# A change to a kernel

A Trainium2 kernel in raw Bass. Each change is traced through the code before it is run; then its result is given, and at the end why.

## The inputs

From the reference program:

~~~python
kernel_name = 'mk_adaln_d1_jaxref_r8_56bee1'
~~~

The reference program's inputs, by name, type and shape:

~~~text
L0_attn_x: float32 [1, 2048, 256]
L0_attn_q_w: float32 [256, 256]
L0_attn_k_w: float32 [256, 256]
L0_attn_v_w: float32 [256, 256]
L0_attn_g_w: float32 [256, 256]
L0_attn_out_w: float32 [256, 256]
L0_attn_fc1_w: float32 [256, 1024]
L0_attn_fc1_b: float32 [1024]
L0_attn_fc2_w: float32 [1024, 256]
L0_attn_fc2_b: float32 [256]
L0_attn_retn_norm_w: float32 [256]
L0_attn_final_norm_w: float32 [256]
L0_ffn_gate_w: float32 [16, 256]
L0_ffn_expert_gate_up: float32 [16, 352, 256]
L0_ffn_expert_down: float32 [16, 256, 176]
L0_ffn_shared_gate_up: float32 [1408, 256]
L0_ffn_shared_down: float32 [256, 704]
L0_ffn_shared_gate_vec: float32 [1, 256]
L0_c: float32 [1, 256]
L0_wmod: float32 [256, 1536]
~~~

## The kernel

This version passes the check below. Parts that the changes do not touch are left out, as marked.

~~~python
from contextlib import ExitStack
from dataclasses import dataclass
import numpy as np
import concourse.bass as bass
from concourse import mybir
F32 = mybir.dt.float32
F32R = mybir.dt.float32r
ALU = mybir.AluOpType
ACT = mybir.ActivationFunctionType
AX = mybir.AxisListType
P = 128
N = 2048
E = 256
KB = E // P
NT = N // P
H = 16
DH = E // H
PAIRS = H // 2
STRIP = 32
F = 1024
FB = F // P
NX = 16
NR = NX + 1
TOPK = 4
I = 176
IT = I - P
GU = 2 * I
SI = 704
SBLOCKS = 6
# ... lines 30 to 32 left out
ETILES = N * TOPK // P + NX
EUSED = ETILES - 1
ROW = E + 4
# ... lines 36 to 38 left out
G = 512
NG = N // G
TPG = G // P
EARLY = NT - TPG - 2
RESULT_QUEUES = 4
# ... lines 44 to 61 left out
    same = (np.arange(P)[:, None] // DH == np.arange(H)[None, :] % (H // 2)).astype(f32)
# ... lines 63 to 80 left out
def per(count, t):
    return t * count + count
RING1 = 4
@dataclass
class Stage:
    sync: object
    gpsimd: object
    scalar: object
    vector: object
    tensor: object
    done: dict
    ahead: object = None
    rows: object = None
# ... lines 94 to 101 left out
def build(nc, io, out):
    ctx = ExitStack()
    dram = {n: nc.dram_tensor(n, shape, F32, kind="Internal").ap() for n, shape in (
        ("dispatched", (EMPTY + RESULT_QUEUES * P, ROW)), ("results", (N * TOPK + (4 + NX) * P, E)), ("x3_rows", (N, E)), ("x4_rows", (N, E)))}
    with ctx:
        scopes = [ctx]
        home = {}
# ... lines 109 to 114 left out
        def sem(name):
            phase_sems.append(nc.alloc_semaphore(name))
# ... lines 117 to 123 left out
        def wait(eng, s, value):
            if isinstance(value, int) and value <= 0:
                return
            eng.wait_ge(s, value)
        bank = [ctx.enter_context(nc.psum_tensor(f"bank{b}", [P, 512], F32)) for b in range(8)]
        ident = sb("ident", [P, P])
        neghalf, eps = sb("neghalf", [P, H]), sb("eps", [P, H])
        gb = sb("gb", [P, E])
        weights = sb("weights", [P, TOPK, NT])
        tile_expert = sb("tile_expert", [P, ETILES], mybir.dt.int32)
        tile_row = sb("tile_row", [P, ETILES], mybir.dt.int32)
        s_filled = nc.alloc_semaphore("filled")
        s_down = nc.alloc_semaphore("down_in")
        late = ctx.enter_context(ExitStack())
        with ExitStack() as routed:
            with ExitStack() as attended:
# ... lines 140 to 145 left out
                place = [nc.sbuf_base + 31 & ~31]
# ... lines 147 to 149 left out
                def at(name, shape, dt=F32):
                    offset = place[0]
                    place[0] = offset + 4 * int(np.prod(shape[1:])) + 31 & ~31
                    return nc.alloc_sbuf_tensor_at(name, shape, dt, offset=offset)
# ... lines 154 to 157 left out
                rows = sb("rows", [P, NT, ROW], side="right")
# ... lines 159 to 161 left out
                logits = sb("logits", [P, NT, NR], side="right")
# ... lines 163 to 195 left out
            place = [home["modb"]]
# ... lines 197 to 200 left out
            wgu = [put("wgu_hi", [P, KB, NX, GU], F32R)]
            assert place[0] >= home["x2T_hi"]
            last = forward.rows(NT - TPG)
            shared = shared_and_dispatch(nc, io, put, sem, wait, alone, bank, gb, weights, tile_expert, tile_row, h3T, rows, logits,
# ... lines 205 to 209 left out
            experts = experts_and_combine(nc, io, sem, wait, alone, bank, ident, gb, weights, tile_expert, tile_row, wgu, rows, dram,
                                          s_down, out, home, shared.done)
            with nc.Block() as block:
                @block.sync
                def _(sp):
                    shared.sync(sp)
                    experts.sync(sp)
                @block.gpsimd
                def _(pool):
                    shared.gpsimd(pool)
# ... lines 220 to 234 stand in the diff
    causal = sb("causal", [P, P])
    parity = sb("parity", [P, 2])
    smask = sb("smask", [P, H, DH + 1])
# ... lines 238 to 257 left out
    hT = [sb(f"hT_{n}", [P, 2, KB, P], F32R) for n in ("hi", "lo")]
# ... lines 259 to 261 left out
    sg = sb("sg", [P, 2, E])
# ... lines 263 to 276 left out
    S = {n: sem("s_" + n) for n in names}
    x_tiles = io["L0_attn_x"].rearrange("a (t p) e -> (a t) p e", p=P)
    def pipeline(eng, body):
        for t in range(NT):
            body(t, t % 2, lambda lag, t=t: t - lag >= 0)
        body(NT, NT % 2, lambda lag: lag >= 1)
# ... lines 283 to 324 left out
        def load_table(dst, name, landed="tables"):
# ... lines 326 to 333 left out
        for table in TABLES:
# ... lines 335 to 412 left out
        def body(t, p, live):
            q = 1 - p
            if t > 3:
                high_weights(t - 1)
            if live(3): square_o(t - 3, q)
            if live(2): evacuate_q(t - 2, p)
            if t == 2:
                act.wait_ge(S["tables"], ALL_TABLES)
            if live(2): evacuate_k(t - 2, p)
            if live(1): split_hT(t - 1, q)
            if live(0): square_h(t, p)
            if live(5): scale_x2(t - 5, q)
            if live(4): square_x2(t - 4, p)
            if live(5): split_x2T(t - 5, q)
            if isinstance(t, int) and t == 1:
                keep_mod(1)
            if live(1): gate(t - 1, q)
            if live(0): scale_h(t, p)
            if live(2): evacuate_oT(t - 2, p)
            if live(3): split_yT(t - 3, q)
            if live(1): value(t - 1, q)
            if 1 <= t <= 3:
                high_weights(t - 1)
# ... lines 436 to 509 left out
        def body(t, p, live):
            q = 1 - p
            if live(0): rstd_x(t, p)
            if live(5): rms_x2(t - 5, q)
            if live(3): mean_o(t - 3, q)
            if live(0): square_mean(t, p)
            if live(3): rms_o(t - 3, q)
            if live(0): rms_h(t, p)
            if live(3): scale_o(t - 3, q)
            if live(4): square_mean2(t - 4, p)
            if live(1): rope_add(t - 1, q)
# ... lines 521 to 543 left out
        def step(name, ins):
            count[name] = count.get(name, 0) + 1
            ins.then_inc(S[name], 1)
            dve.wait_ge(S[name], count[name])
# ... lines 548 to 737 left out
    def tensor(pe, mlp):
# ... lines 739 to 766 left out
        def transpose_h(t, p):
            pe.wait_ge(S["hr"], per(1, t))
            for k in range(KB):
                tr = nc.tensor.transpose(b_hT[:, k * P:k * P + P], hr[:, p, k * P:k * P + P], ident[:, :])
            tr.then_inc(S["hT_ps"], 1)
# ... lines 772 to 809 left out
        def project_vg(t, p):
            wait(pe, S["m1"], per(1, t - 1))
            for k in range(KB):
                mm = product3(b_vg[:, :], [a[:, p, k, :] for a in hT], [w[:, k, 512:1024] for w in wq], k == 0, k == KB - 1)
            mm.then_inc(S["vg_ps"], 1)
        def attend(t, p):
            for pair in ((2, 1), (0, 3)):
                pe.wait_ge(S[f"m{pair[0]}"], per(1, t))
                pe.wait_ge(S[f"m{pair[1]}"], per(1, t))
                for c in range(KB):
                    for row in pair:
                        for e in range(2):
                            h = 8 * c + 2 * row + e
                            strip = STRIP * (h % 4)
                            mm = nc.tensor.matmul(b_o[strip:strip + STRIP, (h // 4) * P:(h // 4) * P + P], vpad[:, p, h, :],
                                                  probs[:, 4 * row + 2 * c + e, :], start=False, stop=(pair[0] == 0 and c == 1), skip_group_check=True)
            mm.then_inc(S["o_ps"], 1)
        def transpose_y(t, p):
            pe.wait_ge(S["y"], per(1, t))
            for k in range(KB):
                tr = nc.tensor.transpose(b_yT[:, k * P:k * P + P], y[:, p, k * P:k * P + P], ident[:, :])
            tr.then_inc(S["yT_ps"], 1)
        def state_update(t, p):
            for a in range(2):
                mm = nc.tensor.matmul(b_st[:, a * 8 * (DH + 1):(a + 1) * 8 * (DH + 1)],
# ... lines 835 to 838 left out
        def body(t, p, live):
# ... lines 840 to 894 left out
    return Stage(sync, gpsimd, scalar, vector, tensor, S)
@dataclass
class Ahead:
    load_spare: object = None
    empty_rows: object = None
    gate_bias: object = None
    add_bias: object = None
    gate_x2: object = None
    residual: object = None
    gelu: object = None
# ... lines 905 to 910 stand in the diff
    RING = RING1
    h3 = early[:, 0:TPG * E].rearrange("p (t e) -> p t e", e=E)
    versus = early[:, TPG * E:(TPG + 2) * E].rearrange("p (t e x) -> p t e x", t=2, x=NX)
    STAGE = 10
    stage = rows[:, STAGE:NT, :].rearrange("p t c -> p (t c)")[:, 0:2 * KB * GU].rearrange("p (c k n) -> p c k n", c=2, k=KB)
    names = """st_in0 st_in1 w_hi w_lo zeros spare_in fill gab xb b1in b2in wr_in x_in0 x_in1 x_in2 x_in3 res1 res f_ps act a_hi a_lo fc2 x3
        st6 mv ve rstd xn h3 tr_ps h32 hi lo lg_ps lg versus ahead order chosen start before
        x3_out row_out0 row_out1 row_out2 row_out3 tab_in""".split()
    S = {n: sem("m_" + n) for n in names}
    x3_tiles = dram["x3_rows"].rearrange("(t p) e -> t p e", p=P)
    x_tiles = io["L0_attn_x"].rearrange("a (t p) e -> (a t) p e", p=P)
    hidden = [bank[n] for n in (7, 5)]
    outs = [[bank[3], bank[0]], [bank[1], bank[4]]]
    b_tr, b_lg = bank[2], bank[6]
    SKEW = 2
    TAIL = FB - TPG
    SCH = 2 * SI // GU
    ahead = Ahead()
    R = normalised_rows(nc, sem, wait, alone, neghalf, ident, modb, h_all, near, early, h3T, rows, logits, order, chosen, before_tile,
                        ebefore, x3_tiles, outs, b_tr, b_lg, 0, S)
    def chunk(n):
        cols = slice(n * GU, n * GU + GU)
        return stage[:, n % 2, :, :], [w[:, :, cols] for w in wsg]
    def sync(sp):
        def load_x(g, i):
            wait(sp, S["res"], (g - 1) * TPG + i + 1)
            sp.dma_start(xt[:, i, :], x_tiles[g * TPG + i, :, :]).then_inc(S[f"x_in{i}"], 16)
        def load_shared(n):
            wait(sp, S["w_lo"], n - 1)
            sp.dma_start(stage[:, n % 2, :, :], io["shared_gu"].rearrange("(k p) n -> p k n", p=P)[:, :, n * GU:n * GU + GU]).then_inc(S[f"st_in{n % 2}"], 16)
# ... lines 941 to 992 left out
    ahead.load_spare, ahead.empty_rows, ahead.gate_bias = load_spare, empty_rows, gate_bias
    ahead.add_bias, ahead.gate_x2, ahead.residual = lambda i: add_bias(0, i), lambda i: gate_x2(0, i), lambda i: residual(0, i)
# ... lines 995 to 1016 left out
    ahead.gelu = lambda b: gelu(0, b)
    def scalar(act):
        for g in range(1, NG):
            for b in range(FB):
                gelu(g, b)
                if g == 1 and b < SCH:
                    st, dst = chunk(b)
                    act.wait_ge(S[f"st_in{b % 2}"], (b // 2 + 1) * 16)
                    nc.scalar.copy(dst[0], st).then_inc(S["w_hi"], 1)
                if b >= TAIL:
                    R.evacuate(g - 1, b - TAIL)
    def split(g, b):
        dve, n = nc.vector, g * FB + b
        dve.wait_ge(S["a_hi"], n + 1)
        nc.vector.tensor_tensor(a1[1][:, b % RING, :], act1[:, b % 2, :], a1[0][:, b % RING, :].bitcast(F32), ALU.subtract).then_inc(S["a_lo"], 1)
    ahead.split = lambda b: split(0, b)
# ... lines 1033 to 1041 left out
                    nc.vector.tensor_tensor(dst[1], st, dst[0].bitcast(F32), ALU.subtract).then_inc(S["w_lo"], 1)
# ... lines 1043 to 1080 left out
    def second_product(g, b):
        pe, n = nc.tensor, g * FB + b
        pe.wait_ge(S["a_lo"], n + 1)
        if n == 0:
            pe.wait_ge(before["m3"], NT)
            pe.wait_ge(before["state"], NT)
        elif n == FB:
            pe.wait_ge(before["oT"], NT)
            pe.wait_ge(before["yT_lo"], NT)
        if b == 0:
            wait(pe, S["x3"], (g - 1) * TPG)
        for i in range(TPG):
            dst = outs[g % 2][i // 2][:, (i % 2) * E:(i % 2) * E + E]
            cols = slice(i * P, i * P + P)
            for j, (an, wn) in enumerate(((0, 0), (0, 1), (1, 0))):
                mm = nc.tensor.matmul(dst, a1[an][:, b % RING, cols], wf2[wn][:, b, :],
                                      start=(b == 0 and j == 0 and i % 2 == 0), stop=(b == FB - 1 and j == 2), skip_group_check=True)
        mm.then_inc(S["fc2"], 1)
    ahead.first_product, ahead.second_product = lambda b: first_product(0, b), lambda b: second_product(0, b)
    def tensor(pe):
        for g in range(1, NG):
            for b in range(FB):
                first_product(g, b)
                if b >= SKEW:
                    second_product(g, b - SKEW)
                else:
                    second_product(g - 1, FB - SKEW + b)
                if b == 0 and g >= 2:
                    R.route(g - 2, TPG - 1)
                if g == 1 and b == TAIL:
                    pe.wait_ge(before["x2_lo"], NT)
                    pe.wait_ge(before["x2"], NT)
                    pe.wait_ge(S["wr_in"], 16)
                if b > TAIL:
                    R.route(g - 1, b - TAIL - 1)
                if b >= TAIL:
                    R.transpose_h3(g - 1, b - TAIL)
        for b in range(FB - SKEW, FB):
            second_product(NG - 1, b)
        R.route(NG - 2, TPG - 1)
# ... lines 1121 to 1146 left out
    sp, pool, act, dve, pe = nc.sync, nc.gpsimd, nc.scalar, nc.vector, nc.tensor
    later = first > 0
    S = S if S else {n: sem("n_" + n) for n in ROW_STEPS}
# ... lines 1150 to 1208 left out
        two = slice(t, t + 2)
# ... lines 1210 to 1217 left out
        two = slice(t, t + 2)
# ... lines 1219 to 1225 left out
            nc.vector.tensor_tensor(before_tile[:, t + n + 1, :], before_tile[:, t + n, :], chosen[:, t + n, :], ALU.add).then_inc(S["before"], 1)
# ... lines 1227 to 1241 left out
def shared_and_dispatch(nc, io, sb, sem, wait, alone, bank, gb, weights, tile_expert, tile_row, h3T, rows, logits,
                        order, chosen, before_tile, ebefore, wsg, wgu, dram, s_filled, s_down, home, last):
    INT = mybir.dt.int32
    NB, LAST = SBLOCKS, SBLOCKS - 1
    HALF = NT // 2
    bank = [bank[n] for n in (0, 3, 5, 7, 1, 4, 2, 6)]
    LG = NG - 1
    RING, SKEW = 3, 2
    wsd = [sb(f"wsd_{n}", [P, NB, E], F32R) for n in ("hi", "lo")]
    hid = sb("hid", [P, 2, G])
# ... lines 1252 to 1255 left out
    wda = [nc.alloc_sbuf_tensor_at(f"wda_{n}", [P, NX, E], F32R, offset=home[f"h3T_{n}"]) for n in ("hi", "lo")]
    x4, sh = sb("s_x4", [P, TPG, E]), sb("sh", [P, 2, E])
    sgate = sb("sgate", [P, NT])
    later, ones = sh[:, 0, 0:P], sh[:, 0, P:2 * P]
    ROUTE = 2 * NX + ETILES + NT * NX
    table = sb("table", [P, ROUTE + 2 + ETILES])
# ... lines 1262 to 1270 left out
    counted, begun, starts, position, lane = sb("counted", [P, 4]), sb("begun", [P, 4]), sb("starts", [P, 2]), sb("position", [P, 2]), sb("lane", [P, 2, 2])
# ... lines 1272 to 1278 left out
    S = {n: sem("r_" + n) for n in names}
    s_sent = [sem(f"r_sent{t}") for t in range(NT)]
    gate_b, up_b, b_rank, b_count = bank[0:2], bank[2:4], bank[6], bank[7]
    outs = [bank[4:6], bank[6:8]]
# ... lines 1283 to 1288 left out
    def chunk(n):
        b = 2 * n
        return (io["shared_d"][b * P:(b + 2) * P, :].rearrange("(b p) n -> p b n", p=P),
                wsd_raw[:, b:b + 2, :], [w[:, b:b + 2, :] for w in wsd])
# ... lines 1293 to 1349 left out
        for dst, name in ((later, "t_later"), (table, "t_route"), (dest, "t_dest"), (unfilled, "t_unfilled")):
# ... lines 1351 to 1359 left out
    def store_last(sp):
# ... lines 1361 to 1363 left out
    def gpsimd(pool):
# ... lines 1365 to 1368 left out
        def low_down(n):
            _, st, dst = chunk(n)
# ... lines 1371 to 1409 left out
        done = 2 * TOPK
        number(0, near2)
        number(0, far2)
        send(0, near2, done + 1, TOPK + 1)
        send(0, far2, done + 2, TOPK + 1)
        for k in range(1, TOPK):
            number(k, near2)
            send(k, near2, done + 2 * k + 1, TOPK + k + 1)
            number(k, far2)
# ... lines 1419 to 1425 stand in the diff
        def exponentials():
            act.wait_ge(S["ez"], 1)
            nc.scalar.activation(ez[:, :, :], ez[:, :, :], ACT.Exp).then_inc(S["exps"], 1)
            nc.scalar.activation(sgate[:, :], logits[:, :, NX], ACT.Exp, scale=-1.0).then_inc(S["exps"], 1)
        def high_down(n):
            _, st, dst = chunk(n)
            split(st, dst, S[f"down_in{n}"], 16)
        def silu(g, b):
            n, m = g * NB + b, P if b < LAST else HROWS
            act.wait_ge(S["g_ps"], n + 1)
            wait(act, S["a_lo"], n - 1)
            nc.scalar.activation(hid[P - m:P, b % 2, :], gate_b[b % 2][0:m, :], ACT.Silu).then_inc(S["act"], 1)
        def high(g, b):
            n, m = g * NB + b, P if b < LAST else HROWS
            act.wait_ge(S["hid"], n + 1)
            wait(act, S["fc2"], n - 2)
            nc.scalar.copy(a1[0][0:m, b % RING, :], hid[0:m, b % 2, :]).then_inc(S["a_hi"], 1)
# ... lines 1443 to 1453 left out
        high(0, 2)
        high_down(2)
# ... lines 1456 to 1461 stand in the diff
                for n in pieces(g, b):
                    if n >= DOWN + NX // 2 - 2:
# ... lines 1464 to 1470 stand in the diff
        done = [0]
        def chain(ins):
            done[0] += 1
            ins.then_inc(S["chain"], 1)
            dve.wait_ge(S["chain"], done[0])
        def flat(x):
            return x[:, :, :].rearrange("p t e -> p (t e)")
        def ascending(lo, hi):
            span = slice(lo * NX, hi * NX)
            chain(nc.vector.tensor_tensor_scan(flat(order)[:, span], same_row[:, span], flat(chosen)[:, span], 0.0, ALU.mult, ALU.add))
            chain(nc.vector.tensor_tensor(order[:, lo:hi, :], order[:, lo:hi, :], chosen[:, lo:hi, :], ALU.mult))
        def rank_early():
# ... lines 1483 to 1485 left out
            nc.vector.tensor_tensor(early_slots[:, :, :], ranked, region.unsqueeze(1).broadcast_to([P, EARLY, NX]), ALU.add).then_inc(S["first"], 1)
# ... lines 1487 to 1493 left out
        def slots(k, late):
            tiles = slice(EARLY, NT) if late else slice(0, EARLY)
# ... lines 1496 to 1498 left out
            nc.vector.tensor_copy(slot[:, k, tiles], slot32[:, k, tiles]).then_inc(S["slots"], 1)
# ... lines 1500 to 1516 left out
            nc.vector.tensor_scalar(tile_expert[0:1, :], b_count[0:1, 0:ETILES], NX - 1.0, None, ALU.min).then_inc(S["tiles"], 1)
            chain(nc.vector.scalar_tensor_tensor(which[:, :], b_count[0:1, ETILES:2 * ETILES], 0.0, empty_row, ALU.is_ge, ALU.mult))
            nc.vector.scalar_tensor_tensor(tile_row[0:1, :], b_count[0:1, ETILES:2 * ETILES], float(EMPTY), which[:, :], ALU.add, ALU.add).then_inc(S["tiles"], 1)
        def less_best():
            chain(nc.vector.tensor_reduce(best[:, :], logits[:, :, 0:NX], AX.X, ALU.max))
            nc.vector.tensor_tensor(ez[:, :, :], logits[:, :, 0:NX], best[:, :].unsqueeze(2).broadcast_to([P, NT, NX]), ALU.subtract).then_inc(S["ez"], 1)
# ... lines 1523 to 1529 left out
        def share():
            chain(nc.vector.tensor_reduce(wsum[:, :], weights[:, :, :].rearrange("p k t -> p t k"), AX.X, ALU.add))
            chain(nc.vector.reciprocal(wrec[:, :], wsum[:, :]))
            nc.vector.tensor_tensor(weights[:, :, :], weights[:, :, :], wrec[:, :].unsqueeze(1).broadcast_to([P, TOPK, NT]), ALU.mult).then_inc(S["weighed"], 1)
        def product(g, b):
            n = g * NB + b
            dve.wait_ge(S["act"], n + 1)
            if b < LAST:
                dve.wait_ge(S["u_ps"], g * LAST + b + 1)
                nc.vector.tensor_tensor(hid[:, b % 2, :], hid[:, b % 2, :], up_b[b % 2][:, :], ALU.mult).then_inc(S["hid"], 1)
            else:
                nc.vector.tensor_tensor(hid[0:HROWS, b % 2, :], hid[HROWS:P, b % 2, :], gate_b[b % 2][HROWS:P, :], ALU.mult).then_inc(S["hid"], 1)
        def low_hidden(g, b):
            n = g * NB + b
            dve.wait_ge(S["a_hi"], n + 1)
            wait(dve, S["fc2"], n - 2)
            if b < LAST:
                nc.vector.tensor_tensor(a1[1][:, b % RING, :], hid[:, b % 2, :], a1[0][:, b % RING, :].bitcast(F32), ALU.subtract).then_inc(S["a_lo"], 1)
            else:
                nc.vector.tensor_tensor(a1[0][HROWS:P, b % RING, :], hid[0:HROWS, b % 2, :], a1[0][0:HROWS, b % RING, :].bitcast(F32),
# ... lines 1550 to 1559 stand in the diff
        def hidden(g, b):
            product(g, b)
            low_hidden(g, b)
# ... lines 1563 to 1620 left out
        def body(g, q):
            if g == 0:
                first_blocks()
            for b in range(3 if g == 0 else 0, NB):
# ... lines 1625 to 1639 stand in the diff
            nc.tensor.matmul(b_rank[:, 0:width], ones[:, :], before_tile[:, cols, :], start=True, stop=False)
            nc.tensor.matmul(b_rank[:, 0:width], later[:, :], chosen[:, cols, :], start=False, stop=True).then_inc(S["rank_ps"], 1)
# ... lines 1642 to 1645 left out
        def count():
            pe.wait_ge(last.S["before"], 2 + TPG)
            for c, t in enumerate((0, HALF, 1, HALF + 1)):
# ... lines 1649 to 1656 left out
        def tiles_in_order():
            pe.wait_ge(S["marks"], 4)
            for n in range(2):
                for c in range(2):
                    mm = nc.tensor.matmul(b_count[0:1, n * ETILES:(n + 1) * ETILES], lane[:, c, n:n + 1], marks[:, c, :], start=(c == 0), stop=(c == 1))
            mm.then_inc(S["tiles_ps"], 1)
        def first_product(g, b):
            n = g * NB + b
            cols = bass.ds(g * G, G)
            for part, dst, done in ((0, gate_b, "g_ps"), (SFULL * P, up_b, "u_ps")):
# ... lines 1667 to 1670 left out
                for k in range(KB):
                    for i, (wn, xn_) in enumerate(((0, 0), (0, 1), (1, 0))):
                        mm = nc.tensor.matmul(dst[b % 2][:, :], wsg[wn][:, k, start:start + P], h3T[xn_][:, k, cols],
                                              start=(k == 0 and i == 0), stop=(k == KB - 1 and i == 2))
                mm.then_inc(S[done], 1)
        def second_product(g, b, q):
            n = g * NB + b
            if isinstance(g, int) and g == 0:
                pe.wait_ge(S["wd_lo"], b // 2 + 1)
            pe.wait_ge(S["a_lo"], n + 1)
            if g == 0 and b == 0:
                pe.wait_ge(last.S["x3"], TPG)
            if b == 0:
                wait(pe, S["sh"], (g - 1) * TPG)
                if isinstance(g, int) and g == 1:
                    pe.wait_ge(S["tiles"], 2)
            for i in range(TPG):
                dst = outs[q][i // 2][:, (i % 2) * E:(i % 2) * E + E]
                for an, wn in ((0, 0), (0, 1), (1, 0)) if b < LAST else ((0, 0), (0, 1)):
                    mm = nc.tensor.matmul(dst, a1[an][:, b % RING, i * P:i * P + P], wsd[wn][:, b, :],
                                          start=(b == 0 and an + wn == 0 and i % 2 == 0), stop=(b == LAST and wn == 1), skip_group_check=True)
            mm.then_inc(S["fc2"], 1)
# ... lines 1693 to 1708 left out
        second_product(0, 2, 0)
# ... lines 1710 to 1712 left out
        second_product(0, 3, 0)
        starts_before()
        def body(g, q):
            for b in range(NB if g else 0):
# ... lines 1717 to 1730 stand in the diff
    bank = [bank[n] for n in (0, 3, 5, 7, 1, 4, 2, 6)]
    XR, YR = 16, RESULT_QUEUES
    TROWS = P // 2
    place = [0]
    def at(name, shape, dt=F32):
        offset = place[0] + 31 & ~31
# ... lines 1737 to 1753 stand in the diff
    CR = 4
    s_ys, s_x4, s_out = [[sem(f"c_{n}{c}") for c in range(CR)] for n in ("ys", "x4", "out")]
    s_sum, s_gated, s_total, s_half = sem("c_sum"), sem("c_gated"), sem("c_total"), sem("c_half")
    ys = nc.alloc_sbuf_tensor_at("ys", [P, CR, TOPK, E], F32, offset=home["rows"])
    x4t = nc.alloc_sbuf_tensor_at("x4t", [P, CR, E], F32, offset=home["stage"])
    total = nc.alloc_sbuf_tensor_at("total", [P, CR, E], F32, offset=home["s_x4"])
    x4_tiles = dram["x4_rows"].rearrange("(t p) e -> t p e", p=P)
    res_tiles = dram["results"][0:N * TOPK, :].rearrange("(t p k) e -> t p k e", k=TOPK, p=P)
    out_tiles = out.rearrange("a (t p) e -> (a t) p e", p=P)
    t_bank, gu_bank, hT_bank, y_bank = bank[0:2], bank[2:4], bank[4:6], bank[6:8]
# ... lines 1764 to 1769 stand in the diff
    def sent_in_all(r):
        return (EUSED - r + YR - 1) // YR * 16
# ... lines 1772 to 1775 left out
    def token_tile(step, first):
        return (step - first) // FRESH if step >= first and (step - first) % FRESH == 0 else None
# ... lines 1778 to 1785 stand in the diff
        for t in range(STEPS):
            body(t, t % XR, lambda lag, t=t: 0 <= t - lag < EUSED)
    LOADED, SUMMED, GATED, ADDED, STORED = WHOLE + XR, WHOLE + 10, WHOLE + 15, WHOLE + 16, WHOLE + 18
    LATE = NT - CR
    def results_sent(eng, t):
        for i in range(YR):
# ... lines 1792 to 1799 stand in the diff
            results_sent(sp, t)
            if t < NT - 1:
                sp.dma_start(ys[:, c, :, :], res_tiles[t, :, :, :]).then_inc(s_ys[c], 16)
# ... lines 1803 to 1820 stand in the diff
        pipeline(body)
        for t in range(token_tiles(LOADED), NT):
            load_results(t, t % CR)
# ... lines 1824 to 1829 stand in the diff
            pool.indirect_dma_start(out=dram["results"], out_offset=bass.IndirectOffsetOnAxis(ap=xe[r][:, E:E + 1].bitcast(INT), axis=0),
                                    in_=yb[:, r % YR, :], in_offset=None).then_inc(s_sent[r % YR], 16)
        def apply_gate(t, c):
            pool.wait_ge(s_sum, per(TOPK, t))
            nc.gpsimd.tensor_tensor(ys[:, c, 0, :], ys[:, c, 0, :], gb[:, :], ALU.mult).then_inc(s_gated, 1)
        def add_rest(t, c):
# ... lines 1836 to 1838 left out
            nc.gpsimd.tensor_tensor(total[:, c, :], ys[:, c, 0, :], x4t[:, c, :], ALU.add).then_inc(s_total, 1)
        def body(j, r, live):
            for f in finished(j):
                send(f, f % XR)
            t = token_tile(j, GATED)
            if t is not None and t < LATE:
                apply_gate(t, t % CR)
            t = token_tile(j, ADDED)
            if t is not None and t < LATE:
                add_rest(t, t % CR)
        pipeline(body)
        for t in range(NT):
            if token_tiles(GATED) <= t < LATE:
                apply_gate(t, t % CR)
            if token_tiles(ADDED) <= t < LATE:
# ... lines 1854 to 1859 stand in the diff
                act.wait_ge(s_down, 16)
                act.wait_ge(before["fc2"], SBLOCKS * NG)
# ... lines 1862 to 1871 stand in the diff
            nc.scalar.activation(sg[:, p, :], gu_bank[p][:, 0:I], ACT.Silu).then_inc(S["sg"], 1)
        def high_h(j, p, q):
            act.wait_ge(S["hT_ps"], per(1, j))
            wait(act, S["y_ps"], per(1, j - 4))
            nc.scalar.copy(hT[0][:, q, :], hT_bank[p][:, 0:2 * P]).then_inc(S["h_hi"], 1)
        def result(j, r):
            act.wait_ge(S["y_ps"], per(1, j))
            wait(act, s_sent[r % YR], sent(j - YR, r))
            nc.scalar.copy(yb[:, r % YR, :], y_bank[r % 2][:, 0:E]).then_inc(S["y"], 1)
        def store(t, c):
# ... lines 1882 to 1895 stand in the diff
        pipeline(body)
        for t in range(token_tiles(STORED), NT):
# ... lines 1898 to 1904 left out
    def vector(dve):
        def low_w(n):
# ... lines 1907 to 1918 stand in the diff
            twice = hx[:, p, P:2 * P].rearrange("p (n c) -> p n c", n=2)[:, :, 0:IT]
            nc.vector.tensor_tensor(twice, sg[:, p, P:I].unsqueeze(1).broadcast_to([P, 2, IT]),
                                    gu_bank[p][:, I + P:GU].unsqueeze(1).broadcast_to([P, 2, IT]), ALU.mult).then_inc(S["hx"], 1)
        def low_h(j, p, q):
            dve.wait_ge(S["h_hi"], per(1, j))
            nc.vector.tensor_tensor(hT[1][:, q, :], hT_bank[p][:, 0:2 * P], hT[0][:, q, :].bitcast(F32), ALU.subtract).then_inc(S["h_lo"], 1)
        def combine(t, c, k):
            if k == 2 and t == NT - 1:
                dve.wait_ge(s_half, 16)
            if k == 0:
                dve.wait_ge(s_ys[c], t_count(t, c))
                nc.vector.tensor_scalar(ys[:, c, 0, :], ys[:, c, 0, :], weights[:, 0, bass.ds(t, 1)], None, ALU.mult).then_inc(s_sum, 1)
                return
            dve.wait_ge(s_sum, per(TOPK, t) - TOPK + k)
            nc.vector.scalar_tensor_tensor(ys[:, c, 0, :], ys[:, c, k, :], weights[:, k, bass.ds(t, 1)], ys[:, c, 0, :], ALU.mult, ALU.add).then_inc(s_sum, 1)
        def finish(t, c):
# ... lines 1935 to 1937 left out
            nc.vector.tensor_tensor(ys[:, c, 0, :], ys[:, c, 0, :], gb[:, :], ALU.mult).then_inc(s_gated, 1)
            dve.wait_ge(s_gated, per(1, t))
            dve.wait_ge(s_x4[c], t_count(t, c))
# ... lines 1941 to 1952 stand in the diff
                    combine(t, t % CR, k)
                    if k == TOPK - 1 and t >= LATE:
                        finish(t, t % CR)
        pipeline(body)
        for t in range(NT):
            for k in range(TOPK):
                if t >= token_tiles(SUMMED + k):
# ... lines 1960 to 2022 stand in the diff
    import concourse.bacc as _bacc
    from concourse.bass_utils import run_bass_kernel_spmd as _run
# ... lines 2025 to 2033 left out
    gu, down = np.transpose(inputs["L0_ffn_shared_gate_up"]), np.transpose(inputs["L0_ffn_shared_down"])
# ... lines 2035 to 2041 left out
    io = {n: nc.dram_tensor(n, a.shape, mybir.dt.from_np(a.dtype), kind="ExternalInput").ap() for n, a in arrays.items()}
# ... lines 2043 to 2046 left out
~~~

## The check

Each version is built for the chip and then run in the instruction-level simulator with its race detector on. The run must end, and the outputs must be finite and agree with the reference within bounds. A version can fail by a data race, a semaphore race, a deadlock, NaN or inf, wrong values, a read of memory that it has not written, or a refusal by the build. The simulator fills memory that was never written with NaN and refuses most reads of bytes that still belong to an earlier tile.

## Change 1, to the kernel above

~~~diff
--- before.py
+++ after.py
@@ -220,15 +220,15 @@
                     experts.gpsimd(pool)
                 @block.scalar
                 def _(act):
-                    shared.scalar(act)
+                    shared.scalar(act, experts.ahead)
                     experts.scalar(act)
                 @block.vector
                 def _(dve):
-                    shared.vector(dve)
+                    shared.vector(dve, experts.ahead)
                     experts.vector(dve)
                 @block.tensor
                 def _(pe):
-                    shared.tensor(pe)
+                    shared.tensor(pe, experts.ahead)
                     experts.tensor(pe)
 def attention(nc, io, sb, sem, wait, alone, bank, ident, neghalf, eps, modb, gb, h_all, x2T, wf1, wf2, wmod, w2_32):
     norm = sb("norm", [P, NT, H])
@@ -905,6 +905,9 @@
     split: object = None
     first_product: object = None
     second_product: object = None
+    high_x: object = None
+    low_x: object = None
+    step: object = None
 def mlp(nc, io, sem, wait, alone, bank, ident, neghalf, modb, h_all, x2T, wf1, wf2, act1, a1, near, early, h3T,
         rows, logits, order, chosen, before_tile, ebefore, wsg, dram, s_filled, before):
     b1, b2, wr, xt, res, (st6, mv, ve, rstd), xn, hT32, fill, spare = near
@@ -1419,7 +1422,7 @@
             send(k, far2, done + 2 * k + 2, TOPK + k + 1)
         for t in range(NT):
             pool.wait_ge(s_sent[t], 16 * TOPK)
-    def scalar(act):
+    def scalar(act, experts):
         def split(st, dst, landed, count):
             act.wait_ge(landed, count)
             nc.scalar.copy(dst[0], st).then_inc(S["w_hi"], 1)
@@ -1456,6 +1459,8 @@
         def body(g, q):
             for b in range(3 if g == 0 else 0, NB):
                 silu(g, b)
+                if g == LG and b == LAST:
+                    experts.high_x(0)
                 high(g, b)
                 if g == 0 and b == NB - 1:
                     exponentials()
@@ -1464,7 +1469,20 @@
                         act.wait_ge(S["g_ps"], NB * NG)
                     split(*piece(n))
         groups(body)
-    def vector(dve):
+    def scale_shared(g, i, q):
+        dve, t, p = nc.vector, g * TPG + i, i % 2
+        dve.wait_ge(S["fc2"], per(NB, g))
+        wait(dve, S["x4"], per(1, t - 2))
+        nc.vector.scalar_tensor_tensor(sh[:, p, :], outs[q][i // 2][:, (i % 2) * E:(i % 2) * E + E], sgate[:, bass.ds(t, 1)],
+                                       gb[:, :], ALU.mult, ALU.mult).then_inc(S["sh"], 1)
+    def add_last(i):
+        pool, t, p = nc.gpsimd, LG * TPG + i, i % 2
+        pool.wait_ge(S["sh"], per(1, t))
+        pool.wait_ge(S[f"x_in{i}"], LG * 16 + 16)
+        nc.gpsimd.tensor_tensor(x4[:, i, :], sh[:, p, :], x4[:, i, :], ALU.add).then_inc(S["x4"], 1)
+    def scale_last(i):
+        scale_shared(LG, i, LG % 2)
+    def vector(dve, experts):
         def low(st, dst, n):
             dve.wait_ge(S["w_hi"], n + 1)
             nc.vector.tensor_tensor(dst[1], st, dst[0].bitcast(F32), ALU.subtract).then_inc(S["w_lo"], 1)
@@ -1550,10 +1568,7 @@
                                         ALU.subtract).then_inc(S["a_lo"], 1)
         def add_shared(g, i, q):
             t, p = g * TPG + i, i % 2
-            dve.wait_ge(S["fc2"], per(NB, g))
-            wait(dve, S["x4"], per(1, t - 2))
-            nc.vector.scalar_tensor_tensor(sh[:, p, :], outs[q][i // 2][:, (i % 2) * E:(i % 2) * E + E], sgate[:, bass.ds(t, 1)],
-                                           gb[:, :], ALU.mult, ALU.mult).then_inc(S["sh"], 1)
+            scale_shared(g, i, q)
             dve.wait_ge(S["sh"], per(1, t))
             dve.wait_ge(S[f"x_in{i}"], g * 16 + 16)
             nc.vector.tensor_tensor(x4[:, i, :], sh[:, p, :], x4[:, i, :], ALU.add).then_inc(S["x4"], 1)
@@ -1625,15 +1640,16 @@
                 if b == SKEW and g > 0:
                     for i in range(TPG):
                         add_shared(g - 1, i, 1 - q)
-                hidden(g, b)
+                product(g, b)
+                if g == LG and b == LAST:
+                    experts.low_x(0)
+                low_hidden(g, b)
                 route(g, b)
                 for n in pieces(g, b):
                     st, dst, _, _ = piece(n)
                     low(st, dst, n)
         groups(body)
-        for i in range(TPG):
-            add_shared(NG - 1, i, (NG - 1) % 2)
-    def tensor(pe):
+    def tensor(pe, experts):
         def ranks(tiles):
             width = len(tiles) * NX
             cols = slice(tiles[0], tiles[-1] + 1)
@@ -1717,14 +1733,17 @@
                 first_product(g, b)
                 if g == 1 and b == 0:
                     tiles_in_order()
+                if g == LG and b == LAST:
+                    experts.step(0)
                 if b >= SKEW:
                     second_product(g, b - SKEW, q)
                 else:
                     second_product(g - 1, NB - SKEW + b, 1 - q)
         groups(body)
-        for b in range(NB - SKEW, NB):
-            second_product(NG - 1, b, (NG - 1) % 2)
-    done = dict(S, store_last=store_last, wda=wda, pieces=NX + NX // 2)
+        second_product(LG, LAST - 1, LG % 2)
+        experts.step(1)
+        second_product(LG, LAST, LG % 2)
+    done = dict(S, store_last=store_last, wda=wda, pieces=NX + NX // 2, scale_last=scale_last, add_last=add_last)
     return Stage(sync, gpsimd, scalar, vector, tensor, done)
 def experts_and_combine(nc, io, sem, wait, alone, bank, ident, gb, weights, tile_expert, tile_row, wgu, rows, dram, s_down, out, home, before):
     INT = mybir.dt.int32
@@ -1737,17 +1756,23 @@
         place[0] = offset + 4 * int(np.prod(shape[1:]))
         return nc.alloc_sbuf_tensor_at(name, shape, dt, offset=offset)
     wda = before["wda"]
+    FIRST = 4
+    place[0] = home["table"]
+    xe = [at(f"xe{r}", [P, ROW]) for r in range(FIRST - 1)]
+    assert place[0] <= home["counted"]
+    xe.append(nc.alloc_sbuf_tensor_at("xe_first", [P, ROW], F32, offset=home["logits"]))
     place[0] = home["wsg_lo"]
-    xe = [at(f"xe{r}", [P, ROW]) for r in range(XR)]
+    xe += [at(f"xe{r}", [P, ROW]) for r in range(FIRST, XR)]
     xT = [at(f"xT_{n}", [P, 2, KB, P], F32R) for n in ("hi", "lo")]
     place[0] = home["hid"]
     wdt = at("wdt", [P, NX, E], F32R)
     place[0] = home["ebefore"]
     sg, hx = at("e_sg", [P, 2, I]), at("hx", [P, 2, 2 * P])
+    assert place[0] <= home["logits"]
     place[0] = home["wsd_hi"]
     hT = [at(f"e_hT_{n}", [P, 4, 2 * P], F32R) for n in ("hi", "lo")]
     yb = at("yb", [P, YR, E])
-    names = "w_hi w_lo zero xT_ps x_hi x_lo gu_ps sg hx hT_ps h_hi h_lo y_ps y".split()
+    names = "w_hi w_lo w_lo2 zero xT_ps x_hi x_lo gu_ps sg hx hT_ps h_hi h_lo y_ps y".split()
     S = {n: sem("e_" + n) for n in names}
     s_in = [sem(f"e_in{r}") for r in range(XR)]
     s_sent = [sem(f"e_sent{r}") for r in range(YR)]
@@ -1764,6 +1789,8 @@
     dispatched = dram["dispatched"]
     NCH = 4
     LAG = 4
+    EASY = 3
+    ahead = Ahead()
     def chunk(n):
         c = slice(4 * n, 4 * n + 4)
         return rows[:, c, 0:E], wdt[:, c, :]
@@ -1778,8 +1805,10 @@
     def token_tiles(first):
         return (STEPS - 1 - first) // FRESH + 1
     def finished(step):
+        if step <= LAG + 1:
+            return [0, 1] if step == LAG + 1 else []
         if step < EUSED - 1:
-            return [step - LAG] if step >= LAG else []
+            return [step - LAG]
         return [EUSED - 1 - LAG, EUSED - LAG] if step == EUSED - 1 else [step - LAG + 1]
     STEPS = EUSED + LAG - 1
     def pipeline(body):
@@ -1792,8 +1821,8 @@
             last = t * FRESH + WHOLE - 1 - i
             eng.wait_ge(s_sent[last % YR], sent(last, last))
     def sync(sp):
-        sp.wait_ge(before["g_ps"], SBLOCKS * NG)
         sp.wait_ge(before["tiles"], 2)
+        sp.wait_ge(before["weighed"], 1)
         def load_results(t, c):
             wait(sp, s_total, t - CR + 1)
             sp.dma_start(x4t[:, c, :], x4_tiles[t, :, :]).then_inc(s_x4[c], 16)
@@ -1803,18 +1832,21 @@
             else:
                 sp.dma_start(ys[:, c, 0:2, :], res_tiles[t, :, 0:2, :]).then_inc(s_ys[c], 16)
         def body(j, r, live):
+            if j == 2:
+                sp.dma_start(rows[:, :, 0:E], io["expert_rest"]).then_inc(s_down, 16)
+            if j == FIRST:
+                sp.wait_ge(before["g_ps"], SBLOCKS * NG)
             if live(0):
                 wait(sp, s_sent[r % YR], sent(j - XR, r))
                 row = sp.value_load(tile_row[0:1, bass.ds(j, 1)], min_val=0, max_val=EMPTY + (YR - 1) * P)
                 sp.dma_start(xe[r][:, 0:E + 1], dispatched[bass.ds(row, P), 0:E + 1]).then_inc(s_in[r], 16)
-            if j == 3:
-                sp.dma_start(rows[:, :, 0:E], io["expert_rest"]).then_inc(s_down, 16)
             if j == 7:
                 before["store_last"](sp)
             if j == LOADED - 1:
                 for i in range(TPG):
                     sp.wait_ge(before[f"x4_out{i}"], 16 * NG)
-                sp.wait_ge(S["w_lo"], NCH)
+                sp.wait_ge(S["w_lo"], EASY)
+                sp.wait_ge(S["w_lo2"], NCH - EASY)
             t = token_tile(j, LOADED)
             if t is not None:
                 load_results(t, t % CR)
@@ -1824,6 +1856,14 @@
     def gpsimd(pool):
         pool.wait_ge(before["weighed"], 1)
         nc.gpsimd.memset(hx[:, :, :], 0.0).then_inc(S["zero"], 1)
+        for i in range(TPG):
+            before["add_last"](i)
+        pool.wait_ge(before["x4"], NT)
+        for n in range(EASY, NCH):
+            pool.wait_ge(S["w_hi"], n + 1)
+            st, dst = chunk(n)
+            nc.gpsimd.tensor_tensor(dst[TROWS:P], st[TROWS:P], dst[TROWS:P].bitcast(F32), ALU.subtract).then_inc(S["w_lo2"], 1)
+        pool.wait_ge(S["w_lo2"], NCH - EASY)
         def send(j, r):
             pool.wait_ge(S["y"], per(1, j))
             alone(pool)
@@ -1854,6 +1894,17 @@
                 add_rest(t, t % CR)
         for r in range(YR):
             pool.wait_ge(s_sent[r], sent_in_all(r))
+    def high_x(j, p):
+        act = nc.scalar
+        act.wait_ge(S["xT_ps"], per(1, j))
+        wait(act, S["gu_ps"], per(1, j - 2))
+        nc.scalar.copy(xT[0][:, p, :, :], t_bank[p][:, 0:E]).then_inc(S["x_hi"], 1)
+    def low_x(j, p):
+        dve = nc.vector
+        dve.wait_ge(S["x_hi"], per(1, j))
+        nc.vector.tensor_tensor(xT[1][:, p, :, :].rearrange("p k s -> p (k s)"), t_bank[p][:, 0:E],
+                                xT[0][:, p, :, :].bitcast(F32).rearrange("p k s -> p (k s)"), ALU.subtract).then_inc(S["x_lo"], 1)
+    ahead.high_x, ahead.low_x = lambda j: high_x(j, j % 2), lambda j: low_x(j, j % 2)
     def scalar(act):
         def high_w(n):
             if n == 0:
@@ -1862,10 +1913,6 @@
             st, dst = chunk(n)
             nc.scalar.copy(dst, st).then_inc(S["w_hi"], 1)
         act.wait_ge(before["weighed"], 1)
-        def high_x(j, p):
-            act.wait_ge(S["xT_ps"], per(1, j))
-            wait(act, S["gu_ps"], per(1, j - 2))
-            nc.scalar.copy(xT[0][:, p, :, :], t_bank[p][:, 0:E]).then_inc(S["x_hi"], 1)
         def silu(j, p):
             act.wait_ge(S["gu_ps"], per(1, j))
             wait(act, S["hx"], per(1, j - 2))
@@ -1882,14 +1929,13 @@
             act.wait_ge(s_total, t + 1)
             act.dma_start(out_tiles[t, :, :], total[:, c, :]).then_inc(s_out[c], 16)
         def body(j, r, live):
-            if live(0): high_x(j, r % 2)
+            if live(0) and j > 0: high_x(j, r % 2)
             if live(1): silu(j - 1, (r - 1) % 2)
             if live(2): high_h(j - 2, r % 2, (r - 2) % 4)
             for f in finished(j):
                 result(f, f % XR)
-            if j in (2, 3):
-                high_w(2 * j - 4)
-                high_w(2 * j - 3)
+            if 1 <= j <= NCH:
+                high_w(j - 1)
             t = token_tile(j, STORED)
             if t is not None:
                 store(t, t % CR)
@@ -1907,12 +1953,9 @@
             dve.wait_ge(S["w_hi"], n + 1)
             st, dst = chunk(n)
             nc.vector.tensor_tensor(dst[TROWS:P], st[TROWS:P], dst[TROWS:P].bitcast(F32), ALU.subtract).then_inc(S["w_lo"], 1)
-        dve.wait_ge(S["zero"], 1)
-        def low_x(j, p):
-            dve.wait_ge(S["x_hi"], per(1, j))
-            nc.vector.tensor_tensor(xT[1][:, p, :, :].rearrange("p k s -> p (k s)"), t_bank[p][:, 0:E],
-                                    xT[0][:, p, :, :].bitcast(F32).rearrange("p k s -> p (k s)"), ALU.subtract).then_inc(S["x_lo"], 1)
         def product(j, p):
+            if j == 0:
+                dve.wait_ge(S["zero"], 1)
             dve.wait_ge(S["sg"], per(1, j))
             wait(dve, S["hT_ps"], per(1, j - 2))
             nc.vector.tensor_tensor(hx[:, p, 0:P], sg[:, p, 0:P], gu_bank[p][:, I:I + P], ALU.mult)
@@ -1941,12 +1984,14 @@
             wait(dve, s_out[c], t_count(t, c) - 16)
             nc.vector.tensor_tensor(total[:, c, :], ys[:, c, 0, :], x4t[:, c, :], ALU.add).then_inc(s_total, 1)
         def body(j, r, live):
-            if live(0): low_x(j, r % 2)
+            if live(0) and j > 0: low_x(j, r % 2)
             if live(1): product(j - 1, (r - 1) % 2)
             if live(2): low_h(j - 2, r % 2, (r - 2) % 4)
-            if j in (2, 3):
-                low_w(2 * j - 4)
-                low_w(2 * j - 3)
+            if 1 <= j <= 2:
+                before["scale_last"](2 * j - 2)
+                before["scale_last"](2 * j - 1)
+            if 2 <= j < 2 + EASY:
+                low_w(j - 2)
             for k in range(TOPK):
                 t = token_tile(j, SUMMED + k)
                 if t is not None:
@@ -1960,63 +2005,70 @@
                     combine(t, t % CR, k)
                     if k == TOPK - 1 and t >= LATE:
                         finish(t, t % CR)
+    pe = nc.tensor
+    def transpose_x(j, r):
+        if j == 0:
+            pe.wait_ge(before["tiles"], 2)
+        if j < 2:
+            pe.wait_ge(before["act"], SBLOCKS * NG - 1 + j)
+            pe.wait_ge(before["hid"], SBLOCKS * NG - 1 + j)
+        pe.wait_ge(s_in[r], (j - r) * (16 // XR) + 16)
+        wait(pe, S["x_lo"], per(1, j - 2))
+        for k in range(KB):
+            tr = nc.tensor.transpose(t_bank[r % 2][:, k * P:k * P + P], xe[r][:, k * P:k * P + P], ident[:, :])
+        tr.then_inc(S["xT_ps"], 1)
+    expert_reg = [nc.tensor.alloc_register(f"expert{r}") for r in range(XR)]
+    def load_expert(j, r):
+        nc.tensor.reg_load(expert_reg[r], tile_expert[0:1, bass.ds(j, 1)])
+    def expert(r):
+        return nc.s_assert_within(nc.tensor.snap(expert_reg[r]), 0, NX - 1, skip_runtime_bounds_check_because="tile_expert is computed as at most NX - 1")
+    def gate_up(j, p, e):
+        pe.wait_ge(S["x_lo"], per(1, j))
+        wait(pe, S["hx"], per(1, j - 2))
+        for k in range(KB):
+            for i, (xn_, wn) in enumerate(((0, 0), (0, 1), (1, 0))):
+                mm = nc.tensor.matmul(gu_bank[p][:, 0:GU], xT[xn_][:, p, k, :], wgu[wn][:, k, e, :],
+                                      start=(k == 0 and i == 0), stop=(k == KB - 1 and i == 2))
+        mm.then_inc(S["gu_ps"], 1)
+    def transpose_h(j, p):
+        if j == 0:
+            pe.wait_ge(before["sh"], NT - TPG)
+        pe.wait_ge(S["hx"], per(1, j))
+        wait(pe, S["h_lo"], per(1, j - 2))
+        for k in range(2):
+            tr = nc.tensor.transpose(hT_bank[p][:, k * P:k * P + P], hx[:, p, k * P:k * P + P], ident[:, :])
+        tr.then_inc(S["hT_ps"], 1)
+    def down(j, r, e):
+        p = r % 2
+        pe.wait_ge(S["h_lo"], per(1, j))
+        wait(pe, S["y"], per(1, j - 2))
+        for i, (hn, wn) in enumerate(((0, 0), (0, 1), (1, 0))):
+            nc.tensor.matmul(y_bank[p][:, 0:E], hT[hn][:, r % 4, 0:P], wda[wn][:, e, :], start=(i == 0), stop=False)
+        for hn in range(2):
+            mm = nc.tensor.matmul(y_bank[p][:, 0:E], hT[hn][:, r % 4, P:2 * P], wdt[:, e, :], start=False, stop=(hn == 1))
+        mm.then_inc(S["y_ps"], 1)
+    def step(j, r, live):
+        if live(0): load_expert(j, r)
+        if live(0): transpose_x(j, r)
+        if live(1): gate_up(j - 1, (r - 1) % 2, expert((r - 1) % XR))
+        if j == LAG + 1:
+            pe.wait_ge(S["w_lo"], EASY)
+            pe.wait_ge(S["w_lo2"], NCH - EASY)
+            pe.wait_ge(before["w_lo"], before["pieces"])
+            pe.wait_ge(before["sh"], NT)
+        for n, f in enumerate(finished(j)):
+            if n == 0:
+                down(f, f % XR, expert(f % XR))
+        if live(2): transpose_h(j - 2, r % 2)
+        for f in finished(j)[1:]:
+            down(f, f % XR, expert(f % XR))
+    def one_step(t):
+        step(t, t % XR, lambda lag: 0 <= t - lag < EUSED)
+    ahead.step = one_step
     def tensor(pe):
-        pe.wait_ge(before["tiles"], 2)
-        def transpose_x(j, r):
-            if j < 2:
-                pe.wait_ge(before["act"], SBLOCKS * NG - 1 + j)
-                pe.wait_ge(before["hid"], SBLOCKS * NG - 1 + j)
-            pe.wait_ge(s_in[r], (j - r) * (16 // XR) + 16)
-            wait(pe, S["x_lo"], per(1, j - 2))
-            for k in range(KB):
-                tr = nc.tensor.transpose(t_bank[r % 2][:, k * P:k * P + P], xe[r][:, k * P:k * P + P], ident[:, :])
-            tr.then_inc(S["xT_ps"], 1)
-        expert_reg = [nc.tensor.alloc_register(f"expert{r}") for r in range(XR)]
-        def load_expert(j, r):
-            nc.tensor.reg_load(expert_reg[r], tile_expert[0:1, bass.ds(j, 1)])
-        def expert(r):
-            return nc.s_assert_within(nc.tensor.snap(expert_reg[r]), 0, NX - 1, skip_runtime_bounds_check_because="tile_expert is computed as at most NX - 1")
-        def gate_up(j, p, e):
-            pe.wait_ge(S["x_lo"], per(1, j))
-            wait(pe, S["hx"], per(1, j - 2))
-            for k in range(KB):
-                for i, (xn_, wn) in enumerate(((0, 0), (0, 1), (1, 0))):
-                    mm = nc.tensor.matmul(gu_bank[p][:, 0:GU], xT[xn_][:, p, k, :], wgu[wn][:, k, e, :],
-                                          start=(k == 0 and i == 0), stop=(k == KB - 1 and i == 2))
-            mm.then_inc(S["gu_ps"], 1)
-        def transpose_h(j, p):
-            if j == 0:
-                pe.wait_ge(before["sh"], NT - TPG)
-            pe.wait_ge(S["hx"], per(1, j))
-            wait(pe, S["h_lo"], per(1, j - 2))
-            for k in range(2):
-                tr = nc.tensor.transpose(hT_bank[p][:, k * P:k * P + P], hx[:, p, k * P:k * P + P], ident[:, :])
-            tr.then_inc(S["hT_ps"], 1)
-        def down(j, r, e):
-            p = r % 2
-            pe.wait_ge(S["h_lo"], per(1, j))
-            wait(pe, S["y"], per(1, j - 2))
-            for i, (hn, wn) in enumerate(((0, 0), (0, 1), (1, 0))):
-                nc.tensor.matmul(y_bank[p][:, 0:E], hT[hn][:, r % 4, 0:P], wda[wn][:, e, :], start=(i == 0), stop=False)
-            for hn in range(2):
-                mm = nc.tensor.matmul(y_bank[p][:, 0:E], hT[hn][:, r % 4, P:2 * P], wdt[:, e, :], start=False, stop=(hn == 1))
-            mm.then_inc(S["y_ps"], 1)
-        def body(j, r, live):
-            if live(0): load_expert(j, r)
-            if live(0): transpose_x(j, r)
-            if live(1): gate_up(j - 1, (r - 1) % 2, expert((r - 1) % XR))
-            if j == LAG:
-                pe.wait_ge(S["w_lo"], NCH)
-                pe.wait_ge(before["w_lo"], before["pieces"])
-                pe.wait_ge(before["sh"], NT)
-            for n, f in enumerate(finished(j)):
-                if n == 0:
-                    down(f, f % XR, expert(f % XR))
-            if live(2): transpose_h(j - 2, r % 2)
-            for f in finished(j)[1:]:
-                down(f, f % XR, expert(f % XR))
-        pipeline(body)
-    return Stage(sync, gpsimd, scalar, vector, tensor, S)
+        for t in range(2, STEPS):
+            one_step(t)
+    return Stage(sync, gpsimd, scalar, vector, tensor, S, ahead)
 _INS = ['L0_attn_x', 'L0_attn_out_w', 'L0_attn_fc1_w',
         'L0_attn_fc1_b', 'L0_attn_fc2_w', 'L0_attn_fc2_b', 'L0_attn_retn_norm_w', 'L0_attn_final_norm_w', 'L0_c', 'L0_wmod']
 def kernel(**inputs):
~~~

### Trace

1. Hunks in order.
- Block: passes `experts.ahead` to shared scalar/vector/tensor. `Ahead` gains three fields.
- Shared scalar: `experts.high_x(0)` between `silu(3,5)` and `high(3,5)`.
- `scale_shared`, `add_last`, `scale_last` split out of `add_shared`; they use `sh`, `x4`, `outs`, sems `sh`, `x4`, `x_in`.
- Shared vector: `experts.low_x(0)` between `product(3,5)` and `low_hidden(3,5)`; the trailing `add_shared` loop goes.
- Shared tensor: `step(0)` after `first_product(3,5)`, `step(1)` before the last `second_product`.
- Experts memory: `xe[0..2]` at `table`, `xe[3]` at `logits`, the rest at `wsg_lo`; `xT` moves; new sem `w_lo2`.
- `finished`: step 4 empty, step 5 gives [0, 1].
- Sync: `g_ps` wait moves to j=4, `weighed` wait added, rows load at j=2, `w_lo` target split 3+1.
- Pool: `add_last` x4 and chunk 3's low half. Act: `high_w` at j=1..4. DVE: `scale_last` at j=1,2, `low_w` at j=2..4.
- Tensor functions hoisted; the w_lo gate moves to j=5.

2. Names. `Stage(..., S, ahead)` puts `ahead` in the seventh field, as declared. `experts` is built before the Block runs. `before["x4"]` and `before["sh"]` come from `dict(S, ...)`. `sent_in_all` and `sent` count entries and do not depend on `finished`.

3. Early tile read: `load_expert(0)` stands before the `tiles` wait, which is now inside `transpose_x`. Is `tile_expert` read too soon? PE already met `pe.wait_ge(S["tiles"], 2)` in `second_product(1,0,...)`. Closed.

4. PSUM. After the permutation, `gate_b`=`t_bank`, `up_b`=`gu_bank`, `outs[0]`=`hT_bank`, `outs[1]`=`y_bank`.
- `transpose_x(0)` writes bank index 0 after act ≥ 23 and hid ≥ 23, so block 4 (n=22) is fully read.
- `first_product(3,5)` uses index 1, which `transpose_x(1)` takes after act and hid 24.
- `gate_up(0)` takes index 2, last read by product n=22; hid 23 covers it. `gate_up(1)` takes index 3, last read at n=21.
- `transpose_h(0)` takes index 4 after sh ≥ 12, which is group 2's last read.
- Group 3's `outs[1]` (indices 6, 7) is not overwritten until `down(0)` at step 5, behind `pe.wait_ge(before["sh"], NT)`.
No bank conflict.

5. Cycle at the junction. PE: `first_product(3,5)`, `step(0)` waits act 23, hid 23, `s_in[0]`; then second products 3 and 4; `step(1)` waits act 24, hid 24, `s_in[1]` and x_lo 1; then second product 5 waits a_lo 24.
Act: `silu(3,5)` needs only g_ps 24 and a_lo 22, then `high_x(0)` needs xT_ps 1. DVE: `product(3,5)` needs act 24, then `low_x(0)` needs x_hi 1, then `low_hidden` needs a_hi 24 and fc2 21.
fc2 21 is block n=20, issued before `step(0)`. a_lo 23 for second product 4 precedes `product(3,5)` on DVE. The chain runs forward.
`s_in[0]` needs shared sync to finish plus `tiles` and `weighed`. Whether shared sync or `share()` depends on work at (3,5) lies in omitted lines.

6. Steps 1 and 2 onward.
- DVE j=1: `low_x(1)`; `product(0)` waits `zero` from Pool; `scale_last(0)`, `(1)` wait fc2 24, which PE posts before step 2, and x4 ≥ 11 and 12, already given by `add_shared`.
- DVE j=2: `low_x(2)`, `product(1)`, `low_h(0)` are fed by step 2; `scale_last(2)` and `(3)` need x4 13 and 14 from Pool's `add_last(0)`, `(1)`, whose sh 13 and 14 exist.
- Pool then needs w_hi 4, posted by act at j=4, fed by xe[4].
- PE step 5 needs w_lo 3 (DVE j=2..4), w_lo2 1, sh 16. All precede it.
- Act j=5: `high_h(3)` waits hT_ps 4, which step 5 posts after `down(0)`; then `result(0)`, `result(1)`. `down(2)` at step 6 waits y 1.
- Middle: finished(6)=[2]. End: finished(78)=[74,75], then 76 at step 79. No entry is skipped.
No cycle.

7. Sync order. Loads 0 to 3 go before the g_ps wait, so `s_in[0]` and `s_in[1]` do not wait for PE's later work. The j=7 `store_last` needs Pool's x4, which needs DVE j=2 only. Act's `high_w(0)` waits s_down from j=2 and fc2 24. Clear.

8. Memory of `xe` and `xT`. `wsg_lo` is presumably 2·1408·4 = 11264 bytes, and 12 xe of 1040 bytes are 12480, so `xT` now spans 12480..16576. Does that hit something still live? The old sixteen xe covered 0..16640 of the same place and were DMA-written after g_ps 24 and tiles. `high_x(0)` comes after act's own g_ps 24 wait, so `xT` lies in bytes already released by that condition.
xe[0..2] need 3120 bytes from `table`, bounded by the assert. `table` is 450 floats (ROUTE = 32+80+256 = 368); its tile arithmetic ends at `tiles` 2, and `wrec`'s last read posts `weighed`. Declarations up to `counted` are omitted.
`logits` holds 272 floats against 260. The `sgate` exponential reads it at group 0; group 2's x4 depends on `sgate`. The x_in reload of `x4` for group 3 must follow that store, but its sync line is omitted.

9. Weights. `wdt` is 16384 bytes from `hid`. `hid` is 4096 and two a1 rings are 6144 each: 16384 if they sit together, all finished at fc2 24. `act.wait_ge(before["fc2"], SBLOCKS * NG)` guards the first write. Then `sh` and `x4`, still live, lie beyond. `e_hT` plus `yb` is 12288 bytes, equal to both `wsd`; `high_h(0)` follows PE's transpose, which follows the last `second_product` in PE order. The Trainium skill's tensor page states that MATMULs start and complete in program order.

10. The rows load at j=2 no longer follows g_ps 24. Are sends still reading `rows`? Loads of `dispatched` already need every send finished, so the same wait should guard both; that wait is in the omitted shared sync. `ys` reuses `rows` only after w_lo 3 and w_lo2 1.

11. Semaphore `x4` now has two incrementers. Could Pool's first increment meet DVE's wait for 12? Pool waits sh 13, whose instruction follows DVE's twelfth `x4` increment in the strict FIFO queue, and the x_in reload ties it further. `w_lo` was split into `w_lo` and `w_lo2`, so DVE and Pool never share a count there. Closed.

12. Pool operands. `sh`, `x4`, `rows`, `wdt` are SBUF; the Trainium skill's GPSIMD page bars only PSUM, and the PSUM read stays on DVE in `scale_shared`. Each core reads its own partitions. `sh` reuse is held by `wait(dve, S["x4"], per(1, t - 2))`.

13. Weighing: no printed line yields a fault. The riskiest access is `xT` and `t_bank[0]` written while group 3 still runs, closed by `pe.wait_ge(before["hid"], SBLOCKS * NG - 1 + j)` and act's g_ps wait. What remains is omitted layout between `table` and `counted`, and shared sync's dependences. The forecast is a pass.

Verdict before the run: it passes the check (chance of passing: 74 in 100).

### Result

The version passed the check.

## Why change 1 passed

A near version failed with a data race:

~~~text
RaceCondition: Serialization hazard (Pool instruction with Q7 core 4 reading SBUF partitions 64-79 then Pool instruction with Q7 core 0 reading SBUF partitions 64-79): the earlier instruction is Pool instruction #327 and engine Pool is only synchronized with Pool instructions through #325 when the current instruction issues; two Q7 cores both reading, or both writing, the same 16 SBUF partitions at the same time can corrupt data and hang the Pool engine (seen on trn2 hardware). Make the Pool engine wait for the earlier instruction's completion before it issues the current one.
Earlier instruction:
[cut]
~~~

From that version to this one:

~~~diff
--- before.py
+++ after.py
@@ -1859,8 +1859,10 @@
         for i in range(TPG):
             before["add_last"](i)
+        pool.wait_ge(before["x4"], NT)
         for n in range(EASY, NCH):
             pool.wait_ge(S["w_hi"], n + 1)
             st, dst = chunk(n)
             nc.gpsimd.tensor_tensor(dst[TROWS:P], st[TROWS:P], dst[TROWS:P].bitcast(F32), ALU.subtract).then_inc(S["w_lo2"], 1)
+        pool.wait_ge(S["w_lo2"], NCH - EASY)
         def send(j, r):
             pool.wait_ge(S["y"], per(1, j))
~~~

The delicate place is Pool's run of SBUF instructions. `add_last` works on all 128 partitions, so its core 4 serves 64-79. The new `dst[TROWS:P]` subtraction starts at partition 64, and cores count from the operand's start, so its core 0 serves 64-79. The rule comes from the message: two Q7 cores reading the same 16 partitions need a completion wait between their instructions. The Trainium skill's GPSIMD page adds that consecutive Pool instructions are no barrier between cores; its stated case is a stale read.

`pool.wait_ge(before["x4"], NT)` supplies the wait: `x4` reaches 16 only when the last `add_last` completes. `pool.wait_ge(S["w_hi"], n + 1)` alone does not, since ScalarE's copies do not depend on the last two adds.

The near version lacked that wait and failed on core 4 then core 0. The pair is likely `add_last(3)` (#327) and the subtraction: Pool's wait for `sh` 16 implies `x4` 14, hence completion through `add_last(1)` (likely #325), leaving two adds uncovered. The closing `pool.wait_ge(S["w_lo2"], NCH - EASY)` covers the way back to later Pool work; removing it alone was not run.

On a chip. No chip run of this version is shown, and a pass in the simulator leaves that open.

The trace in hindsight. The forecast was right. It rested on steps 4 to 7, the banks and the wait order, which hold on recount. Step 12 is false: "Each core reads its own partitions." For `dst[TROWS:P]` core 0 serves 64-79, which core 4 serves in `add_last`. So the risk that sank the near version was dismissed, and neither new Pool wait was examined for it. The byte sums in step 9 recompute, but those of step 8 are false: they leave out the rounding in `offset = place[0] + 31 & ~31`. From an aligned start each 1040-byte `xe` has a stride of 1056, so `xT` spans 12672..16768, the old sixteen `xe` reached 16880, and `xe[0..2]` need 3152 bytes. The conclusion of step 8 stands, since `xT` still ends inside the old range and the assert bounds `xe[0..2]`. Steps 5, 8, 9 and 10 rested partly on left-out lines: shared sync, the declarations between `table` and `counted`, the a1 rings and the guard on sends from `rows`. The pass settles those doubts for the simulator's check only.

To carry over. When a change gives Pool an instruction starting at another partition, recount its cores from that start and look for a completion wait against neighbouring Pool instructions touching the same partitions, reads included.
